# A change to a kernel

A Trainium2 kernel in Tile. Each change is traced through the code before it is run; then its result is given, and at the end why.

## The inputs

From the reference program:

~~~python
kernel_name = 'mk_conv_attn_hybrid_d2_conv_nchw256_8f0463'
~~~

The reference program's inputs, by name, type and shape:

~~~text
x: float32 [8, 256, 32, 32]
L0_conv_q_w: float32 [256, 256]
L0_conv_kv_w: float32 [512, 256]
L0_conv_proj_w: float32 [256, 256]
L0_conv_proj_b: float32 [256]
L0_conv_norm_w: float32 [256]
L0_conv_norm_b: float32 [256]
L0_conv_global_tokens: float32 [256]
L0_conv_ln1_w: float32 [1]
L0_conv_ln1_b: float32 [1]
L0_conv_gqk_w: float32 [512, 256]
L0_conv_gqk_b: float32 [512]
L0_conv_dconv_w: float32 [4, 256, 1, 3, 3]
L0_conv_dconv_b: float32 [4, 256]
L1_attn_Wq: float32 [256, 256]
L1_attn_bq: float32 [256]
L1_attn_Wk: float32 [256, 256]
L1_attn_bk: float32 [256]
L1_attn_Wv: float32 [256, 256]
L1_attn_bv: float32 [256]
L1_ffn_Wr: float32 [256, 8]
L1_ffn_br: float32 [8]
L1_ffn_W1: float32 [8, 256, 256]
L1_ffn_b1: float32 [8, 256]
L1_ffn_g1: float32 [8, 256]
L1_ffn_be1: float32 [8, 256]
L1_ffn_m1: float32 [8, 256]
L1_ffn_v1: float32 [8, 256]
L1_ffn_W2: float32 [8, 256, 256]
L1_ffn_b2: float32 [8, 256]
L1_ffn_g2: float32 [8, 256]
L1_ffn_be2: float32 [8, 256]
L1_ffn_m2: float32 [8, 256]
L1_ffn_v2: float32 [8, 256]
L1_ffn_Wo: float32 [8, 256, 256]
L1_ffn_bo: float32 [8, 256]
~~~

## The kernel

This version passes the check below. Parts that the changes do not touch are left out, as marked.

~~~python
from contextlib import ExitStack
from functools import partial
import concourse.bass as bass
import concourse.tile as tile
from concourse import mybir
from concourse._compat import with_exitstack
F32 = mybir.dt.float32
I32 = mybir.dt.int32
AF = mybir.ActivationFunctionType
ALU = mybir.AluOpType
AX = mybir.AxisListType
PSUM = bass.MemoryType.PSUM
DRAM = bass.MemoryType.DRAM
P = 128
C = 256
HW = 1024
HEADS = 8
DH = 32
SIDES = (32, 16, 11, 5)
OFFS = (0, 1024, 1280, 1401)
NK = 1426
NKC = 12
NT = 25
NS = (0, 528, 781, 836)
NE = 8
# ... lines 26 to 32 stand in the diff
MARGIN = 1.5
LATE = 3.0
AHEAD = {"DVE": 4.0, "ACT": 2.0, "POOL": 1.0, "SP": 10.0}
NEAR = {"DVE": 1.5, "ACT": 2.0, "POOL": 1.0, "SP": 10.0}
OWN = {"pt", "p1"}
BUFS = {"sm": 2, "sx": 1}
AHEAD3 = 3
SUMMED = 4
PACE2 = 8.0
NBOUND = 64
NSTAGED = 64
LIMIT = 1e12
ALL_CHUNKS = [(i * P, min(P, NK - i * P)) for i in range(NKC)]
KEY_CHUNKS = [*ALL_CHUNKS[:-2], (OFFS[2], OFFS[3] - OFFS[2]), (OFFS[3], NT)]
KEY_SLICES = [(0, 512), (512, 512), (1024, 402)]
MAP_SLICES = [(0, 512), (512, 512), (1280, 146)]
K_ID, K_GRP, K_ONE, K_S11, K_S5, K_HEAD, K_I32, K_SEL, K_END = 0, 128, 256, 384, 505, 530, 658, 690, 706
V_NW, V_NB, V_PB, V_GLO, V_GB, V_LW, V_LB, V_DW, V_DB, V_END = 0, 2, 4, 6, 8, 12, 13, 14, 86, 94
class Kit:
    def __init__(self, nc):
        self.nc = nc
        self.n = 0
    def tile(self, pool, shape, tag, bufs=None, slot=None):
        self.n += 1
        if slot is not None:
            return pool.tile(shape, F32, tag=f"{tag}.{slot}", name=f"{tag}_{self.n}", bufs=1)
        return pool.tile(shape, F32, tag=tag, name=f"{tag}_{self.n}", bufs=bufs)
    def rstd(self, out, var, eps):
        nc = self.nc
        nc.vector.tensor_scalar(out, var, eps, None, ALU.add)
        nc.gpsimd.tensor_tensor(out, out, self.mhalf[: out.shape[0], 0:1].to_broadcast(out.shape), ALU.pow)
    def layernorm(self, src, dst, n, eps, work, psum, affine=None):
        nc = self.nc
        for s0 in range(0, n, 512):
            w = min(512, n - s0)
            a, d = src[:, :, s0 : s0 + w], dst[:, :, s0 : s0 + w]
            mean = self.tile(psum, [P, 512], "sm")
            for k in range(2):
                nc.tensor.matmul(mean[:, :w], lhsT=self.inv, rhs=a[:, k, :], start=k == 0, stop=k == 1)
            nc.vector.tensor_tensor(d, a, mean[:, None, :w].to_broadcast([P, 2, w]), ALU.subtract)
# ... lines 73 to 77 left out
            tiles = [(t, min(P, w - t)) for t in range(0, w, P)]
            full = sum(tw == P for _, tw in tiles)
            var = self.tile(psum, [P, 512], "sm")
            for i, (t, tw) in enumerate(tiles):
# ... lines 82 to 86 left out
            self.rstd(r[:, :full], var[:, :full], eps)
            if full < len(tiles):
                tw = tiles[-1][1]
                self.rstd(r[:tw, full : full + 1], var[:tw, full : full + 1], eps)
            diag = self.tile(work, [P, 4, P], "diag")
            nc.gpsimd.tensor_tensor(
                diag[:, :full, :],
                self.ident[:, None, :].to_broadcast([P, full, P]),
                r[:, :full].unsqueeze(2).to_broadcast([P, full, P]),
                ALU.mult,
            )
            if full < len(tiles):
                nc.gpsimd.tensor_tensor(
                    diag[:tw, full, :], self.ident[:tw, :], r[:tw, full : full + 1].to_broadcast([tw, P]), ALU.mult
# ... lines 101 to 104 left out
            rb = self.tile(psum, [P, 512], "sm")
# ... lines 106 to 108 left out
            if full < len(tiles):
# ... lines 110 to 112 left out
            nc.vector.tensor_tensor(d, d, rb[:, None, :w].to_broadcast([P, 2, w]), ALU.mult)
# ... lines 114 to 123 left out
def chain(*gens):
    for g in gens:
        yield from g
def layer0_general(tc, kit, nb, x, t1, consts, consts8, vecs, q_t, kv_t, proj_t, gqk_t):
    nc = tc.nc
    T = kit.tile
    with ExitStack() as ctx:
        wp = ctx.enter_context(tc.tile_pool(name="w0", bufs=1))
        work = ctx.enter_context(tc.tile_pool(name="work0", bufs=1))
# ... lines 133 to 138 left out
        def weight(src, tag, width):
            w = T(wp, [P, 2, width], tag)
            nc.scalar.dma_start(w, src.rearrange("(k p) f -> p k f", p=P))
# ... lines 142 to 156 left out
        ident, grp, head = kit.ident, con[:, K_GRP : K_GRP + P], con[:, K_HEAD : K_HEAD + P]
# ... lines 158 to 167 left out
        nc.vector.tensor_tensor(
            glo,
            con[:, K_SEL : K_SEL + 16].rearrange("p (c h) -> p c h", c=2),
            vec[:, V_GLO : V_GLO + 2].unsqueeze(2).to_broadcast([P, 2, HEADS]),
# ... lines 172 to 221 left out
        def prepare_keys(b):
            xt = xs[b]
            st = T(work, [P, 2, 2, 6], "st")
            mv = T(work, [P, 2, 2], "mv")
            for k in range(2):
                for h in range(2):
                    nc.vector.bn_stats(st[:, k, h, :], xt[:, k, h * 512 : (h + 1) * 512])
                nc.vector.bn_aggr(mv[:, k, :], st[:, k, :, :].rearrange("p h s -> p (h s)"))
# ... lines 230 to 244 left out
            kit.rstd(gr, gv[:, 0:2], 1e-5)
# ... lines 246 to 271 left out
            nc.gpsimd.tensor_tensor(
                flat, flat, con[:, None, K_S11 : K_S11 + 121].to_broadcast([P, 2, 121]), ALU.mult
# ... lines 274 to 285 left out
            nc.vector.tensor_tensor(flat, flat, con[:, None, K_S5 : K_S5 + 25].to_broadcast([P, 2, 25]), ALU.mult)
# ... lines 287 to 296 left out
        def transpose_values(b):
            acc = vs.pop(b)
            for i in range(0, NKC, 2):
                ps = T(psum, [P, 512], "sm")
                part = ALL_CHUNKS[i : i + 2]
                for u, (k0, w) in enumerate(part):
                    for c in range(2):
                        o = u * C + c * P
                        nc.tensor.transpose(ps[:w, o : o + P], acc[:, c, k0 : k0 + w], ident)
                whole = [part] if part[-1][1] == P else [part[:1], part[1:]]
                u = 0
                for group in whole:
                    w, g = group[0][1], len(group)
                    src = ps[:w, u * C : (u + g) * C].rearrange("p (a j d) -> p a j d", j=2, d=DH)
                    dst = vext[:w, i + u : i + u + g].rearrange("p u a s d -> p (u a) s d")
                    nc.vector.tensor_copy(dst[:, :, 0, :], src[:, :, 0, :])
                    nc.scalar.copy(dst[:, :, 2, :], src[:, :, 1, :])
                    u += g
        def global_token(b):
# ... lines 316 to 335 left out
            for kc, (k0, w) in enumerate(ALL_CHUNKS):
                nc.tensor.transpose(ps[:w, kc * 8 : kc * 8 + 8], pg[:, k0 : k0 + w], ident[:HEADS, :HEADS])
# ... lines 338 to 367 left out
            kit.rstd(v, v, 1e-5)
# ... lines 369 to 389 left out
            nc.vector.tensor_tensor(
                wk,
                con[:, None, K_I32 : K_I32 + DH].to_broadcast([P, 2, DH]),
                wv[:, 2:4].unsqueeze(2).to_broadcast([P, 2, DH]),
# ... lines 394 to 400 left out
            nc.vector.tensor_tensor(
                wa,
                ps[:, :64].rearrange("p (c w) -> p c w", c=2),
                wv[:, 0:2].unsqueeze(2).to_broadcast([P, 2, DH]),
# ... lines 405 to 408 left out
            nc.vector.tensor_tensor(wa, wa, r.unsqueeze(2).to_broadcast([P, 2, DH]), ALU.subtract)
# ... lines 410 to 413 left out
            nc.vector.tensor_tensor(wa, wa, rs.unsqueeze(2).to_broadcast([P, 2, DH]), ALU.mult)
            bd = T(work, [P, 2, P], "bd")
            for c in range(2):
                nc.vector.tensor_tensor(
                    bd[:, c, :].rearrange("p (h w) -> p h w", h=4),
                    head.rearrange("p (h w) -> p h w", h=4),
                    wa[:, c : c + 1, :].to_broadcast([P, 4, DH]),
# ... lines 421 to 426 left out
            for c in range(2):
                nc.tensor.transpose(ps[:, c * P : (c + 1) * P], bd[:, c, :], ident)
# ... lines 429 to 446 left out
        qaug, atts = {}, {}
# ... lines 448 to 462 left out
        def row_maxima(n):
# ... lines 464 to 482 left out
            nc.tensor.transpose(ps[:16, :P], nm, ident)
# ... lines 484 to 488 left out
        def attend(n, background, steps):
# ... lines 490 to 492 left out
            for half in range(2):
                sl = slice(half * 512, half * 512 + 512)
                pv = T(psum, [P, 512], "pv")
                late = None
# ... lines 497 to 505 left out
                for kc, (k0, w) in enumerate(ALL_CHUNKS):
# ... lines 507 to 514 left out
                    if late is not None:
                        values(*late)
                    late = kc, w, pt
                    advance(background, steps)
                values(*late)
                nc.vector.tensor_copy(av[:, sl], pv)
            return av
        def finish(n, av):
            b, pair = divmod(n, 4)
            if pair == 0:
                atts[b] = T(work, [P, 2, HW], "att")
            if pair % 2 == 0:
                atts[b, "q"] = T(work, [P, 8, 4, DH], "attq")
            aq = atts[b, "q"]
            ps = T(psum, [P, 8, 4, DH], "sc")
            for qt in range(8):
                nc.tensor.transpose(
                    ps[:, qt].rearrange("p s d -> p (s d)"), av[:, qt * P : (qt + 1) * P], ident
                )
            r = T(work, [P, 8, 2], "attr")
            nc.vector.reciprocal(r, ps[:, :, 1:3, 0])
            a0 = 2 * (pair % 2)
            nc.vector.tensor_tensor(
                aq[:, :, a0 : a0 + 2, :], ps[:, :, 0::3, :], r.unsqueeze(3).to_broadcast([P, 8, 2, DH]), ALU.mult
            )
            if pair % 2:
                ps = T(psum, [P, HW], "sc")
                for qt in range(8):
                    nc.tensor.transpose(
                        ps[:, qt * P : (qt + 1) * P], aq[:, qt].rearrange("p s d -> p (s d)"), ident
                    )
                nc.scalar.copy(atts[b][:, pair // 2, :], ps)
            if pair < 3:
                return
            att, mt, xt = atts[b], mts.pop(b), xs.pop(b)
            for m in range(2):
                ps = T(psum, [P, HW], "sc")
                for half in range(2):
                    sl = slice(half * 512, half * 512 + 512)
                    for c in range(2):
                        nc.tensor.matmul(
                            ps[:, sl],
                            lhsT=mt[:, c, m * P : (m + 1) * P],
                            rhs=att[:, c, sl],
                            start=c == 0,
                            stop=c == 1,
                        )
                nc.vector.scalar_tensor_tensor(
                    xt[:, m, :], ps, vec[:, V_PB + m : V_PB + m + 1], xt[:, m, :], ALU.add, ALU.add
                )
            nc.gpsimd.dma_start(t1[b], xt)
            if b + 2 < nb:
                xs[b + 2] = load_x(b + 2)
# ... lines 568 to 576 left out
        for n in range(4 * nb):
# ... lines 578 to 586 left out
            if done is not None:
                finish(*done)
            if pair == 0:
                ahead = (prepare_keys(b + 1),) if b + 1 < nb else ()
                background = chain(global_token(b), *ahead)
            elif pair == 2:
                background = prepare_values(b + 1) if b + 1 < nb else chain()
# ... lines 594 to 596 left out
        finish(*done)
class Flow:
# ... lines 599 to 616 left out
    def __init__(self, tc, kit):
# ... lines 618 to 621 left out
        self.ready, self.read, self.writer, self.reader, self.slots, self.open = {}, {}, {}, {}, {}, set()
        self.pe = self.Engine(self, "PE", nc.tensor)
        self.ve = self.Engine(self, "DVE", nc.vector)
# ... lines 625 to 635 left out
        self.credit, self.port = [0.0, 0.0], 0.0
    def tile(self, pool, shape, tag, bufs=1):
# ... lines 638 to 648 left out
    def drop(self, *tiles):
        self.held.difference_update(map(self.key, tiles))
# ... lines 651 to 658 left out
    def cost(self, engine, op, out, ins):
        n = 1
        for s in (out.shape if op != "bn_stats" else ins[0].shape)[1:]:
# ... lines 662 to 778 left out
        return [f"{name}/{i}" for i in range(len(cut) - 1) if cut[i] < a.offset + a.free_size() and a.offset < cut[i + 1]]
    def spawn(self, gen, rank):
        thread = [gen, next(gen, None), rank]
        if thread[1] is not None:
            at = next((i for i, t in enumerate(self.threads) if t[2] > rank), len(self.threads))
            self.threads.insert(at, thread)
        return thread
    def landed(self, name):
        return self.ready.get(name, 0.0) + LATE * (self.writer.get(name) == "DMA")
    def runnable(self, need, rank=0):
        engine, tiles, tag = need
        if engine is None:
            return tiles()
        at = max([self.landed(n) for t in tiles for n in self.keys(t)], default=0.0)
        pe = self.now["PE"]
        if engine == "PE":
            until = max(pe, self.free("sc") - 0.5)
# ... lines 796 to 802 stand in the diff
        now = self.now[engine]
        return now <= pe + AHEAD[engine] if at <= now + 0.3 else at <= pe + NEAR[engine]
    def resume(self, thread):
        pe = self.now["PE"]
        thread[1] = next(thread[0], None)
        if thread[1] is None:
            self.threads = [t for t in self.threads if t is not thread]
        self.credit[thread[2] >= FILLER] -= self.now["PE"] - pe
    def step(self, pace=None):
        self.closed = pace is None
        if pace is not None:
            for i in range(2):
                self.credit[i] = min(self.credit[i] + pace[i], CAP[i] * pace[i])
        while True:
            thread = next((t for t in self.threads if self.runnable(t[1], t[2])), None)
            if thread is None:
                return
            self.resume(thread)
    def finish(self, done):
        while not done():
            self.credit, self.closed = [1.0, 1.0], False
            thread = next((t for t in self.threads if t[1][0] is None and self.runnable(t[1])), None)
            self.resume(thread or min((t for t in self.threads if self.possible(t[1])), key=self.start))
    def start(self, thread):
        engine, tiles, tag = thread[1]
        at = max([self.ready.get(n, 0.0) for t in tiles for n in self.keys(t)], default=0.0)
# ... lines 829 to 832 left out
def attention(tc, kit, f, outer, ended, nb, consts, x, t1, t2, hn, bounds, vecs, q_t, kv_t, proj_t, gqk_t, wqk, wqkv, vecs1, w1_d, w1c, gate_d, wrc, vecs2, bnvec, w2_d, h2d, between, pre, held):
    nc = tc.nc
    with ExitStack() as ctx:
        l1, shared = outer
        wp = ctx.enter_context(tc.tile_pool(name="w0", bufs=1))
        work = ctx.enter_context(tc.tile_pool(name="work0", bufs=1))
        psum = ctx.enter_context(tc.tile_pool(name="psum0", bufs=1, space=PSUM))
        def T(pool, shape, tag, bufs=1):
            return f.tile(pool, shape, tag, bufs=bufs)
        def small():
            if f.also and f.free("sx") < min(map(f.end, f.slots.get("sm", [None]))):
                return T(psum, [P, 512], "sx")
            return T(shared, [P, 512], "sm", bufs=2)
# ... lines 846 to 853 left out
        def weight(src, tag, width, pool=wp):
            w = T(pool, [P, 2, width], tag)
            nc.scalar.dma_start(w, src.rearrange("(k p) f -> p k f", p=P))
# ... lines 857 to 869 left out
        ident, grp = kit.ident, con[:, K_GRP : K_GRP + P]
# ... lines 871 to 892 left out
        def rstd(out, var, eps, scale=1.0):
            f.ve.tensor_scalar(out, var, scale, eps, ALU.mult, ALU.add)
            f.pool.tensor_tensor(out, out, kit.mhalf[: out.shape[0], 0:1].to_broadcast(out.shape), ALU.pow)
        def mix():
            y = T(wp, [P, 2], "gy")
            f.ve.tensor_copy(y, vec[:, V_LB : V_LB + 1].to_broadcast([P, 2]))
# ... lines 899 to 901 left out
            ps = small()
# ... lines 903 to 916 left out
            f.ve.tensor_tensor(
                wk,
                heads[:, None, P:].to_broadcast([P, 2, DH]),
                wv[:, 2:4].unsqueeze(2).to_broadcast([P, 2, DH]),
# ... lines 921 to 923 left out
            ps = small()
# ... lines 925 to 927 left out
            f.ve.tensor_tensor(
                wa,
                ps[:, :64].rearrange("p (c w) -> p c w", c=2),
                wv[:, 0:2].unsqueeze(2).to_broadcast([P, 2, DH]),
# ... lines 932 to 935 left out
            f.ve.tensor_tensor(wa, wa, r.unsqueeze(2).to_broadcast([P, 2, DH]), ALU.subtract)
# ... lines 937 to 943 left out
            f.ve.tensor_tensor(wa, wa, rs.unsqueeze(2).to_broadcast([P, 2, DH]), ALU.mult)
            bd = T(l1, [P, 2, P], "rec1")
            for c in range(2):
                f.ve.tensor_tensor(
                    bd[:, c, :].rearrange("p (h w) -> p h w", h=4),
                    head.rearrange("p (h w) -> p h w", h=4),
                    wa[:, c : c + 1, :].to_broadcast([P, 4, DH]),
# ... lines 951 to 953 left out
            ps = small()
            for c in range(2):
                f.pe.transpose(ps[:, c * P : (c + 1) * P], bd[:, c, :], ident)
# ... lines 957 to 960 left out
            ps = small()
# ... lines 962 to 972 left out
            ps = small()
# ... lines 974 to 992 left out
        todo, done, read, freed, key_parts, normalised = [], [], [2], [0], [0], [0]
        def pe(*tiles, tag=None):
            return "PE", tiles, tag
        def ve(*tiles):
            return "DVE", tiles, None
        def act(*tiles, tag=None):
            return "ACT", tiles, tag
        def pool(*tiles):
            return "POOL", tiles, None
        def sp(*tiles):
            return "SP", tiles, None
        def until(cond):
            return None, cond, None
# ... lines 1006 to 1009 left out
        def hold():
            yield until(lambda: not pooling)
            pooling.append(True)
        def halve(p, small_p):
# ... lines 1014 to 1021 left out
            halved.append(small_p)
# ... lines 1023 to 1029 left out
        def small_maps(b, c):
            yield until(lambda: len(convolved) >= 2 * b - 2 + c + 1)
            t = smaps[b, c] = T(work, [P, NS[3]], f"small{c}")
# ... lines 1033 to 1035 left out
            f.spawn(join(b, c), 1)
        def join(b, c):
            yield until(lambda: counts[b, c] == 4 and (b == 0 or {(b - 1, 0), (b - 1, 1)}.issubset(marks)))
# ... lines 1039 to 1050 left out
        def copy_small(ps, b, c, keys):
            for s in (2, 3):
                n = SIDES[s]
                src = ps[:, OFFS[s] - OFFS[2] : OFFS[s] - OFFS[2] + n * n]
                f.act.activation(level(smaps[b, c], s, keys), src.rearrange("p (h w) -> p h w", w=n), AF.Copy)
# ... lines 1056 to 1059 left out
        def maps(b, xp):
            for m in (2, 3, 0, 1):
                c = m % 2
                yield until(
# ... lines 1064 to 1067 left out
                for s0, w in MAP_SLICES:
                    if s0 >= HW:
                        if m >= 2:
                            yield from small_maps(b, c)
                        f.spawn(counted(halve(p, level(smaps[b, c], 1, m < 2)), b, c), 1)
                    src = source(xp, s0, w)
                    yield pe(src, tag="sm")
                    ps = small()
                    for k in range(2):
                        f.pe.matmul(
                            ps[:, :w],
                            lhsT=kvw[:, k, m * P : (m + 1) * P],
                            rhs=src[:, k, :],
# ... lines 1081 to 1094 left out
                todo.append((c, p, acc))
# ... lines 1096 to 1102 left out
        def first_diagonals():
# ... lines 1104 to 1106 left out
            for c in range(2):
                yield act(vec, mid)
                f.act.activation(middle[:, c, :], ident, AF.Copy, scale=mid[:, c * 4 : c * 4 + 1])
                for i, tap in enumerate((0, 1, 2, 3, 5, 6, 7, 8)):
                    yield act(vec)
                    f.act.activation(rest[:, 8 * c + i, :], ident, AF.Copy, scale=dw(c, 0, tap))
        def first_maps(xp):
# ... lines 1114 to 1128 left out
            ]:
                if s0 == HW:
                    yield until(lambda: pooled)
# ... lines 1132 to 1135 left out
                src = source(xp, s0, w)
                yield pe(src, tag="sm")
                ps = small()
                for k in range(2):
                    f.pe.matmul(
                        ps[:, :w],
                        lhsT=kvw[:, k, m * P : (m + 1) * P],
                        rhs=src[:, k, :],
# ... lines 1144 to 1154 left out
                if s0 == 512:
                    f.spawn(counted(halve(p, level(smaps[0, c], 1, m < 2)), 0, c), 0)
                    large.append(("map", m))
                if (m, s0) == (1, 512):
                    f.spawn(first_keys(0), 1)
                    f.spawn(queries(0, xp[0]), 3)
                    f.spawn(first_keys(1), 5)
        def first_keys(half):
            n = SIDES[0]
            middle, rest = first["diag"]
            for m in range(2):
# ... lines 1166 to 1168 left out
                ps = small()
# ... lines 1170 to 1183 left out
            large.append(("keys", half))
# ... lines 1185 to 1196 left out
        def small_taps(b):
            for c in range(2):
                yield until(lambda: (b, c) in joined)
                for s in range(1, 4):
                    yield from taps(c, s, smaps[b, c], joined[b, c])
                convolved.append((b, c))
        def first_taps():
            for m in (2, 3):
                yield until(lambda: ("map", m) in large)
                yield from taps(m - 2, 0, *first[m])
                large.append(("values", m))
                read[0] += 1
            yield from small_taps(0)
            done.extend(first[m][1] for m in (2, 3, 0, 1))
        def convolve():
            for b in range(1, nb):
                for m in range(4 * b, 4 * b + 4):
                    yield until(lambda: len(todo) > m)
                    c, p, acc = todo[m]
                    yield from taps(c, 0, p, acc)
                    read[0] += 1
                    done.append(acc)
                yield from small_taps(b)
        def statistics(st, n, eps, mean=None):
            var = T(l1, [P, n], f"var{n}")
            dev = T(l1, [P, n], f"dev{n}")
            if mean is not None:
                f.ve.tensor_tensor(mean, st[:, :, 1], st[:, :, 4], ALU.add)
            f.ve.tensor_tensor(dev, st[:, :, 1], st[:, :, 4], ALU.subtract)
# ... lines 1226 to 1232 stand in the diff
            chunks = KEY_CHUNKS[k0 : k0 + 4]
            if keys is not None:
                chunks = [(o + keys * d, w) for (o, w), d in zip(((0, P), (P, P), (528, 121), (781, 25)), (272, 272, 132, 30))]
            st = T(work, [P, 4, 6], "tst", bufs=2)
            f.pool.memset(st, 1.0)
            for i in range(0, 4, 2):
                span = slice(chunks[i][0], chunks[i][0] + 2 * P) if keys is None else slice(None)
                yield pe(*(acc[:, span] for acc in accs), tag="sm")
                ps = small()
                for u, (o0, w) in enumerate(chunks[i : i + 2]):
                    for c in range(2):
                        o = u * C + c * P
                        f.pe.transpose(ps[:w, o : o + P], accs[c][:, o0 : o0 + w], ident)
                if chunks[i + 1][1] == P:
                    f.act.activation(dst[:, i : i + 2, :], ps.rearrange("p (u c) -> p u c", u=2), AF.Copy)
                else:
# ... lines 1249 to 1251 left out
            for u, (_, w) in enumerate(chunks):
                f.ve.bn_stats(st[:w, u, :], dst[:w, u, :])
            yield ve(st)
            mean = T(work, [P, 4], "tmean", bufs=3)
            r = statistics(st, 4, 1e-5, mean)
# ... lines 1257 to 1264 left out
        def pool_levels(xi, xl):
# ... lines 1266 to 1300 left out
            f.ve.tensor_tensor(flat, flat, con[:, None, K_S5 : K_S5 + 25].to_broadcast([P, 2, 25]), ALU.mult)
            pooling.clear()
            pooled.append(True)
        def prepare(b):
            if b:
                yield until(lambda: len(asked) == 4)
            xi = xs.pop(b) if b in xs else load_x(b)
            st = T(work, [P, 2, 2, 6], "st")
            mv = T(work, [P, 2, 2], "mv")
            for k in range(2):
                yield ve(xi[:, k, :])
                for h in range(2):
                    f.ve.bn_stats(st[:, k, h, :], xi[:, k, h * 512 : (h + 1) * 512])
                f.ve.bn_aggr(mv[:, k, :], st[:, k, :, :].rearrange("p h s -> p (h s)"))
            mean, var = mv[:, :, 0], mv[:, :, 1]
            yield pe(mv, tag="sm")
            gm = small()
# ... lines 1318 to 1326 left out
            gv = small()
# ... lines 1328 to 1330 left out
            rstd(gr, gv[:, 0:2], 1e-5)
# ... lines 1332 to 1337 left out
            if b == 0:
                f.spawn(pool_levels(xi, xl), 2)
# ... lines 1340 to 1350 left out
        def queries(b, xi):
            for c in range(2):
                if b == 0:
                    qs[b, c] = T(work, [P, HW], "q", bufs=2)
                for half in range(2):
# ... lines 1356 to 1360 left out
                    ps = small()
# ... lines 1362 to 1373 left out
                    else:
                        asked.append((c, half))
        def fetch_queries():
            for b in range(1, nb):
                for c in range(2):
                    yield until(lambda: made[0] > b and turn[0] >= 2 * b - 1 + c)
                    q = qs[b, c] = T(work, [P, HW], "q", bufs=2)
                    f.sp.dma_start(q, hn[b][:, c])
        def value_tokens(b, g):
            if g == 2:
                yield until(lambda: len(convolved) >= 2 * b + 2 and (b == 0 or spent[0] >= 4 * b))
# ... lines 1385 to 1387 left out
            else:
                yield until(lambda: {("values", 2), ("values", 3)}.issubset(large))
# ... lines 1390 to 1399 left out
        def key_tokens(b, g):
            if g == 2:
                yield until(lambda: len(convolved) >= 2 * b + 2)
# ... lines 1403 to 1405 left out
            else:
                yield until(lambda: ("keys", g) in large)
# ... lines 1408 to 1411 left out
            for c in range(2):
                if g == 0:
                    yield until(lambda: turn[0] >= 2 * b - 2 + c)
# ... lines 1415 to 1417 left out
                ps = small()
                for u, (_, tw) in enumerate(KEY_CHUNKS[4 * g : 4 * g + 4]):
                    f.pe.transpose(ps[:, u * P : u * P + tw], kt[:tw, u, c * P : (c + 1) * P], ident[:tw, :tw])
# ... lines 1421 to 1426 left out
        def keys_and_values(b):
            yield until(lambda: b == 0 or len(done) >= 4 * b + 2 and turn[0] >= 2 * b - 2)
            vts[b] = {}
            for g in range(3):
                f.spawn(value_tokens(b, g), 2)
            if b:
                yield until(lambda: {0, 1}.issubset(vts[b]))
                freed[0] += 1
                yield until(lambda: len(done) >= 4 * b + 4)
            for g in range(2):
                yield from key_tokens(b, g)
            if b == 0:
                yield until(lambda: {0, 1}.issubset(vts[b]))
# ... lines 1440 to 1498 left out
        def sums(n, pairs):
            rows = [P] * (NKC // 2 - 1) + [KEY_CHUNKS[NKC - 2][1]]
            if n < SUMMED:
                yield until(lambda: normalised[0] == n)
                total = None
                for i in range(NKC // 2):
                    yield until(lambda: len(pairs) > i)
# ... lines 1506 to 1518 left out
            for i in range(1, NKC // 2):
                yield until(lambda: len(pairs) > i)
# ... lines 1521 to 1525 left out
            yield until(lambda: normalised[0] == n)
            yield pe(pairs[0], tag="sm")
            total = small()
# ... lines 1529 to 1534 left out
        def normalise(b, c, sl, total, n):
            att = atts[b, c][:, sl]
# ... lines 1537 to 1543 left out
            f.ve.transpose(turned, two[:, 16:].to_broadcast([P, 16, DH]))
            f.ve.tensor_tensor(att, att, rec, ALU.mult)
            normalised[0] += 1
            if c and sl.start:
                f.spawn(project(b), 1)
            yield act(two)
            f.act.activation(T(work, [P, 32, 1], "bin"), two, AF.Copy, accum_out=hi[:, column[n] : column[n] + 1])
        def project(b):
            if b == nb - 1:
                yield until(lambda: f.vacant("pt"))
                last = T(work, [P, 2, HW], "pt", bufs=6)
                f.sp.dma_start(last, x[b].rearrange("(k p) n -> p k n", p=P))
            for m in range(2):
                for half in range(2):
                    sl = slice(half * 512, half * 512 + 512)
                    xt = last[:, m, sl] if b == nb - 1 else T(work, [P, 512], "xr")
                    yield pe(atts[b, 0], atts[b, 1], xt, tag="sm")
                    ps = small()
                    for c in range(2):
                        f.pe.matmul(
                            ps, lhsT=mt[:, c, m * P : (m + 1) * P], rhs=atts[b, c][:, sl], start=c == 0, stop=c == 1
                        )
                    if b == nb - 1:
                        yield ve(ps, xt)
                        f.ve.scalar_tensor_tensor(xt, ps, bias[:, m : m + 1], xt, ALU.add, ALU.add)
                    else:
                        yield act(ps)
                        f.act.activation(xt, ps, AF.Identity, bias=bias[:, m : m + 1])
                        yield pool(xt)
                        f.pool.dma_start(out=t1[b][:, m, sl], in_=xt, accum_op=ALU.add)
            if b == nb - 1:
                f.sp.dma_start(t1[b], last)
                f.drop(last)
# ... lines 1577 to 1603 stand in the diff
                rb = small()
                f.pe.matmul(
                    rb[:, : m * P], lhsT=kit.ones, rhs=diag.rearrange("p t q -> p (t q)"), start=True, stop=True
                )
# ... lines 1608 to 1621 stand in the diff
                    ps = small()
                    for u in range(2):
                        tok = slice((2 * g + u) * P, (2 * g + u + 1) * P)
                        for k in range(2):
                            f.pe.matmul(
                                ps[:, u * C : (u + 1) * C], lhsT=t[:, k, tok], rhs=wv[:, k, :], start=k == 0, stop=k == 1
                            )
                    f.act.activation(v[:, 2 * g : 2 * g + 2, :], ps.rearrange("p (u c) -> p u c", u=2), AF.Copy)
                for n in range(4):
                    q = slice(n * C, n * C + C)
                    if n % 2 == 0:
                        y = T(l1, [P, 2, 512], "y")
                        for m in range(2):
                            yield pe(t, tag="sm")
                            ps = small()
                            for k in range(2):
# ... lines 1638 to 1646 left out
                    for g in range(4):
                        yield until(lambda: 16 * b + 4 * n + g < 4 * taken[0] + 6)
                        yield pe(y, tag="sm")
                        ps = small()
# ... lines 1651 to 1660 left out
                        p1.append(T(l1, [P, 2, C], "p1", bufs=6))
                        f.act.activation(p1[g], ps.rearrange("p (u c) -> p u c", u=2), AF.Exp, scale=SCALE1)
                    probabilities.append((b, q, p1, v))
        def outputs():
            for i in range(4 * nb):
                yield until(lambda: len(probabilities) > i)
                b, q, p1, v = probabilities[i]
                yield until(lambda: scaled[0] >= i - 1)
                res = T(l1, [P, 2, C], "res", bufs=2)
                f.sp.dma_start(res, t1[b][:, :, q])
                s = T(l1, [P, 2, C], "s")
                yield ve(*p1[:2])
                f.ve.tensor_tensor(s, p1[0], p1[1], ALU.add)
                for g in range(2, 4):
                    yield ve(p1[g])
                    f.ve.tensor_tensor(s, s, p1[g], ALU.add)
                f.ve.tensor_tensor(s[:, 0, :], s[:, 0, :], s[:, 1, :], ALU.add)
                yield pe(s, tag="sm")
                ps = small()
                f.pe.matmul(ps[:, :C], lhsT=kit.ones, rhs=s[:, 0, :], start=True, stop=True)
                yield ve(ps)
                parts = T(l1, [P, 8, DH], "turn1")
                f.ve.transpose(parts.rearrange("p j i -> p (j i)"), ps[:, :C])
                rec = T(l1, [P, C], "rec1")
                two = T(l1, [P, 16, 1], "two1")
# ... lines 1686 to 1691 stand in the diff
                    for kc in range(8):
                        if kc % 4 == 0 and (m or kc):
                            yield pe()
                        f.pe.matmul(
                            ps[:, m * C : (m + 1) * C],
                            lhsT=v[:, kc, m * P : (m + 1) * P],
                            rhs=p1[kc // 2][:, kc % 2, :],
                            start=kc == 0,
# ... lines 1700 to 1705 stand in the diff
                f.ve.tensor_tensor(m2, m2, rec[:, None, :].to_broadcast([P, 2, C]), ALU.mult)
                for m in range(2):
                    f.ve.scalar_tensor_tensor(res[:, m, :], m2[:, m, :], gb[:, m : m + 1], res[:, m, :], ALU.add, ALU.add)
                f.sp.dma_start(t2[b][:, :, q], res)
                f.spawn(norm(b, q, res), 5)
                n = 8 * (i // 4) + 4 + i % 4
                yield act(two)
                f.act.activation(T(l1, [P, 16, 1], "bin1"), two, AF.Copy, accum_out=lo[:, n : n + 1])
        scaled = [0]
        def norm(b, q, o):
            yield from scale_tokens(o, C)
            f.sp.dma_start(hn[b][:, :, q], o)
            scaled[0] += 1
            written[0] += 1
            ended[0] = written[0] // 4
        def centred(cm, src, width, dst):
            yield pe(src, cm, tag="sm")
            ps = small()
            for m in range(2):
                for k in range(2):
                    f.pe.matmul(
                        ps[:, m * width : (m + 1) * width],
                        lhsT=cm[:, k, m * P : (m + 1) * P],
                        rhs=src[:, k, :],
# ... lines 1730 to 1734 left out
        def weights1():
# ... lines 1736 to 1742 left out
            for k in range(2):
                for m in range(2):
                    f.ve.tensor_scalar(
                        cm[:, k, m * P : (m + 1) * P], ident, float(k == m), 1.0 / C, ALU.mult, ALU.subtract
                    )
            yield pe(raw, tag="sm")
            ps = small()
# ... lines 1750 to 1769 left out
            ps = small()
# ... lines 1771 to 1781 left out
            f.ve.tensor_copy(u0, ps[:, 0:2].unsqueeze(2))
            yield from centred(cm, u0, 1, gu.unsqueeze(2))
# ... lines 1784 to 1787 left out
            for i in range(2):
# ... lines 1789 to 1792 left out
                rstd(s, v_, 1e-3)
# ... lines 1794 to 1811 left out
            ready.append(True)
# ... lines 1813 to 1817 left out
        def experts_ahead():
            yield until(lambda: made[0] == nb and key_parts[0] == 3 * nb)
# ... lines 1820 to 1832 left out
            while True:
# ... lines 1834 to 1837 left out
                if projected[0] == nb or len(held["todo"]) < 3:
                    return
                held["todo"].pop(0)
                for layer in range(2):
                    out = T(work, [P, 2, 512], "acc", bufs=3)
                    for m in range(2):
                        if layer or m:
                            yield pe(h, tag="sm")
                        ps = small()
# ... lines 1847 to 1859 left out
                            bias=bnvec[:, o + 2 * NE : o + 2 * NE + 1],
                            scale=bnvec[:, o : o + 1],
                        )
                    h = out
                f.sp.dma_start(h2d[i], h)
                pre.add(i)
                t = i // NE + 2
                if i % NE and t < 6 and ended[0] > t:
                    fetch(t)
        def unit(b, c, sl, n, pairs):
            total = yield from sums(n, pairs)
            yield from normalise(b, c, sl, total, n)
        atts = {}
        f.spawn(chain(*map(keys_and_values, range(nb))), 2)
        f.spawn(first_diagonals(), 3)
        f.spawn(chain(first_taps(), convolve()), 7)
# ... lines 1876 to 1882 stand in the diff
        order = [*range(8), NKC - 1, *range(8, NKC - 1)]
        steps = [
            (b, c, half, kc)
            for b in range(nb)
            for c in range(2)
            for half in range(2)
            for kc in order
            if kc < NKC - 1 or c + half == 0
        ]
        units = 0
        pts = {}
        for i in range(len(steps) + 1):
            if i < len(steps):
                b, c, half, kc = steps[i]
                sl = slice(half * 512, half * 512 + 512)
                if kc % 4 == 0:
                    f.finish(lambda: key_parts[0] > 3 * b + kc // 4)
                if (half, kc) == (0, 0):
                    f.finish(lambda: (b, c) in qs and (b or (c, 0) in asked))
                    turn[0] = 2 * b + c
                    atts[b, c] = T(work, [P, HW], "att", bufs=2)
                if kc == NKC // 2 and b < nb - 1:
                    f.sp.dma_start(t1[b][:, c, sl], x[b, c * P : (c + 1) * P, sl])
                if b == 0 and kc == 0:
                    f.finish(lambda: (c, half) in asked)
                if kc == NKC - 1:
                    f.finish(lambda: key_parts[0] > 3 * b + 2 and (b, 1) in qs and (b or len(asked) == 4))
                    tail_scores(b)
                else:
                    f.finish(lambda: f.vacant("pt"))
                    pts[i] = scores(b, c, sl, kc)
                f.step()
            if i and steps[i - 1][3] < NKC - 1:
                b1, c1, half1, kc1 = steps[i - 1]
                if kc1 == 0:
                    pv = T(psum, [P, 512], "pv")
                    pairs = []
                    sl1 = slice(half1 * 512, half1 * 512 + 512)
                    f.spawn(unit(b1, c1, sl1, units, pairs), 0)
                    units += 1
                f.finish(lambda: kc1 // 4 in vts[b1])
                values(b1, c1, kc1, pts[i - 1], pv)
                spent[0] += kc1 == 3
                if kc1 % 2:
                    f.drop(pts[i - 1])
                    add(kc1, pts.pop(i - 1), pts[i - 2])
                    pairs.append(pts.pop(i - 2))
                if kc1 == NKC - 2:
                    u = 2 * c1 + half1
                    tail_values(b1, u, pv)
                    pairs.append(pts.pop(i - 1))
                    tail_add(u, pairs[-1])
                    f.finish(lambda: projected[0] >= b1)
                    f.act.activation(atts[b1, c1][:, sl1], pv, AF.Copy)
            if i < len(steps):
                f.step((PACE, PACE1))
        f.columns, f.keep = False, None
        f.finish(lambda: projected[0] == nb)
        f.finish(lambda: aside[1] is None)
        f.also.clear()
        f.finish(lambda: f.free("sx") < NEVER)
def layer1_general(tc, kit, nb, t1, t2, hn, wqkv, vecs1):
    nc = tc.nc
    T = kit.tile
    with ExitStack() as ctx:
        wp = ctx.enter_context(tc.tile_pool(name="w1", bufs=1))
        work = ctx.enter_context(tc.tile_pool(name="work1", bufs=1))
        psum = ctx.enter_context(tc.tile_pool(name="psum1", bufs=2, space=PSUM))
        def load(b):
            t = T(work, [P, 2, HW], "t", bufs=2)
            nc.sync.dma_start(t, t1[b])
            return t
# ... lines 1955 to 1976 left out
        for b in range(nb):
# ... lines 1978 to 2004 left out
            if b + 1 < nb:
                gens.append(before(b + 1))
            background = chain(*gens)
            def probabilities(qt):
# ... lines 2009 to 2019 left out
                st = T(work, [P, 4], "st", bufs=2)
                nc.vector.tensor_reduce(st[:, 0:1], ps, AX.X, ALU.max, negate=True)
                nc.vector.tensor_scalar(st[:, 1:2], st[:, 0:1], SCALE1, None, ALU.mult)
                p = T(work, [P, HW], "p", bufs=2)
                nc.scalar.activation(p, ps, AF.Exp, bias=st[:, 1:2], scale=SCALE1, accum_out=st[:, 2:3])
                nc.vector.reciprocal(st[:, 3:4], st[:, 2:3])
                nc.vector.tensor_scalar(p, p, st[:, 3:4], None, ALU.mult)
                return p
            def transposed(qt, p, pt):
                ps = T(psum, [P, 8, P], "sc")
                for kc in range(8):
                    nc.tensor.transpose(ps[:, kc, :], p[:, kc * P : (kc + 1) * P], kit.ident)
# ... lines 2032 to 2049 left out
            late = None
            for qt in range(8):
# ... lines 2052 to 2055 left out
                if late is not None:
                    output(*late)
                    late = None
                if qt % 2:
                    late = qt // 2, pt
                p = ahead
                advance(background, 4)
            output(*late)
            advance(background, 10**6)
        advance(after(nb - 1), 10**6)
def experts(tc, kit, nb, t2, hn, h2d, w1c, w2_d, wo_d, bnvec, bo_d, gate_d, wrc, consts8, gtd, out, f, outer, ended, early, pre, held):
    with ExitStack() as ctx:
        l1, shared = outer
        wp = ctx.enter_context(tc.tile_pool(name="w2", bufs=1))
        work = ctx.enter_context(tc.tile_pool(name="work2", bufs=1))
        psum = ctx.enter_context(tc.tile_pool(name="psum2", bufs=1, space=PSUM))
        wg = early.enter_context(tc.tile_pool(name="wg", bufs=1, side="right"))
        T = f.tile
        xs = {}
        def load(tile_i):
            half, b = divmod(tile_i, nb)
            f.finish(lambda: ended[0] > b)
# ... lines 2078 to 2104 left out
        def gates():
# ... lines 2106 to 2130 left out
            f.ve.tensor_tensor(gate, gate, br[:, None, :].to_broadcast([P, 8, NE]), ALU.add)
            red = T(wg, [P, 8], "red")
            f.ve.tensor_reduce(red, gate, AX.X, ALU.max)
            f.ve.tensor_tensor(gate, gate, red.unsqueeze(2).to_broadcast([P, 8, NE]), ALU.subtract)
# ... lines 2135 to 2139 left out
            f.ve.tensor_tensor(gate, gate, red.unsqueeze(2).to_broadcast([P, 8, NE]), ALU.mult)
            for half in range(2):
                yield "PE", (gate,), "sm"
                ps = T(shared, [P, 512], "sm", bufs=2)
                for ft in range(4):
                    f.pe.transpose(ps[:NE, ft * P : (ft + 1) * P], gate[:, 4 * half + ft, :], kit.ident)
# ... lines 2146 to 2156 left out
            gated.append(added)
# ... lines 2158 to 2162 left out
        def half(dst, wt, e, src, s, c, m):
            ps = bank()
            for k in range(2):
                f.pe.matmul(ps, lhsT=wt[:, k, m * P : (m + 1) * P], rhs=src[:, k, :], start=k == 0, stop=k == 1)
# ... lines 2167 to 2217 left out
        def sums(banks, tag, bufs):
# ... lines 2219 to 2225 left out
            f.ve.tensor_tensor(c[:, 0::2, :], p1.to_broadcast([P, 2, C]), p26, ALU.add)
            f.ve.tensor_tensor(u, c[:, 2:3, :].to_broadcast([P, 2, C]), p57, ALU.add)
# ... lines 2228 to 2230 left out
        late, stored, made = [], set(pre), set(pre)
        def flush():
            while late:
                late.pop()()
        def layer7(e, w, s, src, t, first, tag, bufs, then):
            banks = [bank() for _ in range(4)]
            products(banks, w[e], s[e], src, t, True, True)
# ... lines 2238 to 2242 left out
            late.append(relu)
# ... lines 2244 to 2258 left out
        def second(i, staged):
# ... lines 2260 to 2264 left out
            src = h1s.pop(i)
# ... lines 2266 to 2271 left out
            if i in tms:
                layer7(e, w2, s2, src, tms.pop(i), 2, "h2", 6, then)
            else:
                h = T(work, [P, 2, 512], "h2", bufs=6)
                for m in range(2):
                    half(h, w2[e], e, src, 2, 3, m)
# ... lines 2278 to 2285 left out
        f.spawn(gates(), 7)
# ... lines 2287 to 2324 left out
        f.finish(lambda: gated)
# ... lines 2326 to 2330 left out
        def spread(e, sl):
            gb[e] = T(wp3, [P, 1, 512], f"gate{e}")
            f.sp.dma_start(gb[e][:, 0, :], gtd[e : e + 1, sl].to_broadcast([P, 512]))
# ... lines 2334 to 2336 left out
        def weigh(i, eng=f.ve):
# ... lines 2338 to 2343 left out
            f.ve.tensor_tensor(h, h, gb[e].to_broadcast([P, 2, 512]), ALU.mult)
# ... lines 2345 to 2413 left out
):
    nc = tc.nc
    nb = x.shape[0]
    kit = Kit(nc)
    T = kit.tile
# ... lines 2419 to 2422 left out
    kit.ident = con[:, K_ID : K_ID + P]
# ... lines 2424 to 2437 left out
        l1 = early.enter_context(tc.tile_pool(name="l1", bufs=1, side="right"))
# ... lines 2439 to 2458 left out
    T = kit.tile
# ... lines 2460 to 2464 left out
        ps = T(psum, [P, 2], "chk")
        nc.tensor.matmul(ps, lhsT=kit.ones, rhs=tot, start=True, stop=True)
# ... lines 2467 to 2532 left out
def kernel(**inputs):
# ... lines 2534 to 2537 left out
    for name, a in _layout(inputs).items():
        arrays[f"in_{name}_dram"] = a
        args.append(nc.dram_tensor(f"in_{name}_dram", a.shape, mybir.dt.from_np(a.dtype), kind="ExternalInput").ap())
    nb = arrays["in_x_dram"].shape[0]
    args.append(nc.dram_tensor("out_0_dram", (nb, C, HW), F32, kind="ExternalOutput").ap())
# ... lines 2543 to 2546 left out
~~~

## The check

Each version is built for the chip and then run in the instruction-level simulator with its race detector on. The run must end, and the outputs must be finite and agree with the reference within bounds. A version can fail by a data race, a semaphore race, a deadlock, NaN or inf, wrong values, a read of memory that it has not written, or a refusal by the build. The simulator fills memory that was never written with NaN and refuses most reads of bytes that still belong to an earlier tile. Tile gives a tile its slot at its first write; tiles of one tag take their slots in the order in which the code first writes them, while other ready work may be reordered; a deadlock over slots is found when the kernel is built.

## Change 1, to the kernel above

~~~diff
--- before.py
+++ after.py
@@ -26,7 +26,8 @@
 SCALE0 = DH ** -0.5
 SCALE1 = C ** -0.5
 FILLER = 5
-PACE = 4.0
+SPARE = 9
+PACE = 1.2
 PACE1 = 2.0
 CAP = (1.5, 1.5)
 NEVER = 1e9
@@ -796,7 +797,7 @@
             slot = self.free(tag) if tag is not None else 0.0
             return (
                 not self.closed
-                and (self.credit[rank >= FILLER] > 0 or pe < until - 0.5)
+                and (rank < SPARE and self.credit[rank >= FILLER] > 0 or pe < until - 0.5)
                 and at + MARGIN <= until
                 and slot <= until
             )
@@ -1226,7 +1227,7 @@
             f.ve.tensor_tensor(var, st[:, :, 2], st[:, :, 5], ALU.add)
             f.ve.tensor_tensor(dev, dev, dev, ALU.mult)
             f.ve.scalar_tensor_tensor(var, dev, C / 4.0, var, ALU.mult, ALU.add)
-            r = T(l1, [P, n], f"rstd{n}", bufs=3)
+            r = T(l1, [P, n], f"rstd{n}", bufs=5 if n == 4 else 3)
             rstd(r, var, eps, 1.0 / C)
             return r
         def by_tokens(accs, dst, k0, keys=None):
@@ -1577,27 +1578,28 @@
             projected[0] += 1
         def scale_tokens(src, n):
             tiles = n // P
-            st = T(l1, [P, tiles, 6], f"st{tiles}")
-            for g in range(0, tiles, 2):
-                yield pe(src, tag="sm")
-                ps = small()
-                for u in range(2):
-                    for c in range(2):
-                        o = u * C + c * P
-                        f.pe.transpose(ps[:, o : o + P], src[:, c, (g + u) * P : (g + u + 1) * P], ident)
-                yield ve(ps)
-                for u in range(2):
-                    f.ve.bn_stats(st[:, g + u, :], ps[:, u * C : (u + 1) * C])
-            yield ve(st)
-            r = statistics(st, tiles, 1e-5)
-            for g in range(0, tiles, 4):
-                m = min(4, tiles - g)
+            m = min(4, tiles)
+            def measure(a):
+                st = T(l1, [P, m, 6], f"st{m}", bufs=8 // m if tiles > m else 1)
+                for g in range(a, a + m, 2):
+                    yield pe(src, tag="sm")
+                    ps = small()
+                    for u in range(2):
+                        for c in range(2):
+                            o = u * C + c * P
+                            f.pe.transpose(ps[:, o : o + P], src[:, c, (g + u) * P : (g + u + 1) * P], ident)
+                    yield ve(ps)
+                    for u in range(2):
+                        f.ve.bn_stats(st[:, g - a + u, :], ps[:, u * C : (u + 1) * C])
+                yield ve(st)
+                return statistics(st, m, 1e-5)
+            def apply(g, r):
                 yield pool(r)
                 diag = T(l1, [P, m, P], f"diag{m}")
                 f.pool.tensor_tensor(
                     diag,
                     ident[:, None, :].to_broadcast([P, m, P]),
-                    r[:, g : g + m].unsqueeze(2).to_broadcast([P, m, P]),
+                    r.unsqueeze(2).to_broadcast([P, m, P]),
                     ALU.mult,
                 )
                 yield pe(diag, tag="sm")
@@ -1608,14 +1610,30 @@
                 yield ve(rb)
                 d = src[:, :, g * P : (g + m) * P]
                 f.ve.tensor_tensor(d, d, rb[:, None, : m * P].to_broadcast([P, 2, m * P]), ALU.mult)
+            r = yield from measure(0)
+            if tiles == m:
+                yield from apply(0, r)
+                return
+            applied = []
+            def first_half():
+                yield from apply(0, r)
+                applied.append(True)
+            f.spawn(first_half(), 6)
+            late = yield from measure(m)
+            yield until(lambda: applied)
+            yield from apply(m, late)
         projected, taken, written, probabilities = [0], [0], [0], []
+        scaling, later = [0], []
         def layer1():
             for b in range(nb):
                 yield until(lambda: projected[0] > b and ready)
                 t = T(l1, [P, 2, HW], "t")
                 f.sp.dma_start(t, t1[b])
                 yield from scale_tokens(t, HW)
-                yield until(lambda: written[0] >= 4 * b)
+                scaling[0] = b + 1
+                if later:
+                    later[0][2] = FILLER
+                yield until(lambda: taken[0] >= 4 * b)
                 v = T(l1, [P, 8, C], "v")
                 for g in range(4):
                     yield pe(t, tag="sm")
@@ -1686,6 +1704,8 @@
                 f.ve.tensor_copy(two[:, :8], parts[:, :, 0:1])
                 f.ve.reciprocal(two[:, 8:], parts[:, :, 0:1])
                 f.ve.transpose(rec.rearrange("p (j i) -> p j i", i=DH), two[:, 8:].to_broadcast([P, 8, DH]))
+                if i % 4 in (3,) and scaling[0] <= b + 1 < nb:
+                    later[0][2] = SPARE
                 yield pe(*p1, v, tag="sm")
                 ps = small()
                 for m in range(2):
@@ -1700,6 +1720,7 @@
                             stop=kc == 7,
                         )
                 taken[0] += 1
+                later[0][2] = FILLER
                 f.drop(*p1)
                 yield ve(ps, rec)
                 m2 = ps.rearrange("p (m q) -> p m q", m=2)
@@ -1876,7 +1897,7 @@
         f.spawn(fetch_queries(), 0)
         f.spawn(chain(*map(prepare, range(nb))), 4)
         f.finish(lambda: key_parts[0] > 0)
-        f.spawn(chain(mix(), weights1(), outputs()), 5)
+        later.append(f.spawn(chain(mix(), weights1(), outputs()), 5))
         f.spawn(layer1(), 6)
         aside = f.spawn(experts_ahead(), 8)
         f.columns, f.keep = True, small
~~~

### Trace

1. The diff, hunk by hunk.
- Constants: `SPARE = 9` is new, and `PACE` goes from 4.0 to 1.2. Both affect tracing order only.
- `runnable`: a PE thread of rank 9 or more runs only when `pe < until - 0.5`.
- `statistics`: tag `rstd4` in pool `l1` gets `bufs=5`, and the other sizes keep 3.
- `scale_tokens`: split into `measure` and `apply`. Tags `st8`, `var8`, `dev8` and `rstd8` disappear. For `n = HW` the tags are `st4` (bufs 2), `var4`, `dev4`, `rstd4` and `diag4`, and a new thread `first_half` runs at rank 6.
- `layer1`: sets `scaling`, resets the rank of `later[0]`, and waits on `taken[0]` instead of `written[0]` before it allocates `v`.
- `outputs`: sets its own rank to `SPARE` before the value matmuls and back to `FILLER` after them.
- Spawn: the thread of `outputs` is kept in `later`.

2. Shapes in `scale_tokens`.
- For `HW`: `tiles = 8`, `m = 4`, and `st` has `bufs = 8 // 4 = 2`. `measure(0)` runs g = 0, 2 and writes `st[:, 0..3]` from tokens 0 to 511. `measure(4)` runs g = 4, 6 with index `g - a + u` = 0..3, from tokens 512 to 1023.
- `r` is [P, 4] and is broadcast to [P, 4, P]. `apply(0)` scales `src[:, :, 0:512]`, and `apply(4)` scales 512:1024.
- For `C`: `tiles = 2`, `m = 2`, and the conditional gives `bufs = 1`. `measure(0)` and `apply(0)` run, then the function returns.
- Every column of `st` is written on all 128 partitions before `statistics` reads it. The operands and engines are unchanged, and for `diag` GpSimd still reads only the SBUF tiles `ident` and `r`.

3. Do the two halves touch the same bytes of `t`? `first_half` rewrites tokens 0:512 while `measure(4)` transposes tokens 512:1024, so the ranges are disjoint. The statistics of each half are read before that half is scaled, because `apply` needs the `r` that comes from those reads. `yield until(lambda: applied)` places `apply(m, late)` after `apply(0, r)`. The projections in `layer1` are therefore traced after both scalings. The closure's `r` is not rebound, since the second result is named `late`.

4. Tag `diag4` has one slot. The first `diag` is written by GpSimd and read by the `rb` matmul inside `apply(0)`. `applied.append(True)` follows that matmul. The second `T(l1, [P, m, P], "diag4")` comes only after the `until`, so its slot has no reader still to be traced. With `tiles = 2`, `diag2` and `st2` are used as before.

5. Tags `var4` and `dev4`, one slot each, are now shared between `by_tokens` and `layer1`. `statistics` contains no yield. Allocation, writes, reads and `rstd(r, var, ...)` are traced in one block, so two callers cannot interleave inside it. The last reader of `var` is the `tensor_scalar` on VectorE, ahead of the next block's write on the same queue. That order cannot form a cycle.

6. Tag `rstd4` has 5 slots. Can more than 5 be live at once?
- `by_tokens` callers are three `value_tokens` threads and one `key_tokens` sequence, and they worked with 3 slots.
- `layer1` adds at most two, `r` and `late`, which makes 3 + 2 = 5.
- The slots run short if `late` stays unread while 5 further `rstd4` tiles are written and no other slot comes free. Between its write and its read lie only the end of `first_half` and a `yield pool(r)`. That span would need five `by_tokens` calls, each with transposes and gated by `turn`, `done` and `convolved`.
- Where `by_tokens` reads `r` (lines 1257 to 1264) and how `Flow.tile` picks slots (638 to 648) are left out.
- All `rstd4` allocations come from this one line, so `bufs` is 5 for every one of them.

7. The wait changes from `written` to `taken`. What did the old wait protect?
- `v` has one slot. The readers of batch b−1's `v` are the matmuls in `outputs` for i = 4(b−1) to 4b−1, and `taken[0] += 1` follows each group.
- For b = 1, `taken[0] >= 4` means all four groups on batch 0's `v` are traced before the new `v` is allocated. For b = 0 the wait passes at once, and the last batch behaves like b = 1.
- `hn` is shared, so the order of its accesses matters. `layer1(b)` has no printed write to `hn`. `norm` writes `hn[b-1]`, and `fetch_queries` reads `hn[b]` for queries well before `projected[0] > b`.
- `res` has 2 slots and is still guarded by `scaled[0] >= i - 1`.
- `p1` has 6 slots and is still guarded by `16 * b + 4 * n + g < 4 * taken[0] + 6`. For b = 1, n = 0, g = 3 this reads 19 < 22.
- The remaining `norm` of batch b−1 now overlaps `layer1(b)`. They share `sm` PSUM tiles through `small()`, and they use different statistics tags (size 2 against size 4).
The weaker wait still covers the one buffer allocated right after it.

8. Can rank `SPARE` stall the tracing?
- At i = 3 and b = 0, `scaling[0]` is 1. The chain `1 <= 1 < nb` holds, so the rank becomes 9.
- The thread then runs in `step` only when PE is idle. `finish` picks among possible threads by `start`, without any printed use of rank.
- `resume` indexes `credit[thread[2] >= FILLER]`, which is index 1 for both 5 and 9.
- The rank returns to 5 either when `layer1` ends the next scaling or after the matmuls.
- Scaling of batch 1 needs `projected[0] > 1` and the `t` slot. It does not need `taken`, so the two threads do not wait on each other.
- A pause at `yield pe()` can keep one `sm` tile with its accumulation open. `small()` hands out separate tiles, so no other group shares that bank. `runnable` checks `self.free(tag)`, whose body is left out.
- For the last batch, `b + 1 < nb` is false and the rank stays 5.

9. Is `later[0]` filled in time? `f.spawn` runs the chain only to its first yield, in `mix()` or `weights1()`, and `later.append` follows. `outputs` reaches `later[0]` only after `probabilities` has an entry from `layer1`, which is spawned on the next line. The list holds the thread by then.

10. Space in `l1`, unpadded, per partition. Removed: `st8` 192 B, `var8` and `dev8` 32 B each, and `rstd8` 3 × 32 B. Added: `st4` 2 × 96 B and `rstd4` 2 × 16 B. The total does not grow.

11. `PACE = 1.2` gives ranks under 5 less PE credit per step, so background threads are traced later. The printed data orders rest on `until` and `f.finish` conditions and not on pace. Tile supplies the semaphores from the traced accesses.

12. Weighing. No printed line gives a wrong index, an unwritten read or an illegal operand. The riskiest new access is the earlier write of `v`, which `yield until(lambda: taken[0] >= 4 * b)` closes. The remaining risk is a slot deadlock on `rstd4` or `sm` under the new tracing order, and the lines that decide it are partly left out. The forecast is a pass.

Verdict before the run: it passes the check (chance of passing: 77 in 100).

### Result

The version read memory that it had not written, or went out of bounds.

~~~text
RuntimeError: Attempt to read data for sbuf tensor att_572_2395 (id: 272) accessed memory that's potentially conflicting with
  - att_272_678 (line 60, id: 90)
~~~

## Trying a fix

The message says that a read of `att_572_2395` met bytes that still belong to `att_272_678`, so that part of the newer "att" tile had not been written. The first write of a half is `f.act.activation(atts[b1, c1][:, sl1], pv, AF.Copy)`, yet `pairs.append(pts.pop(i - 1))` comes before it, with `f.finish(lambda: projected[0] >= b1)` between them. The sixth pair lets `sums` end, and `normalise` then runs `f.ve.tensor_tensor(att, att, rec, ALU.mult)` inside that `finish`. `PACE = 1.2` leaves `project(0)` likely untraced there at b1 = 1, so the `finish` has threads to resume; before, it likely returned at once. The repair must keep threads from running between the sixth pair and the copy. The copy cannot precede the wait, which gets `project`'s reads of the older tile traced first, so the wait moves ahead of the append.

~~~diff
--- before.py
+++ after.py
@@ -1952,7 +1952,7 @@
                     u = 2 * c1 + half1
                     tail_values(b1, u, pv)
+                    f.finish(lambda: projected[0] >= b1)
                     pairs.append(pts.pop(i - 1))
                     tail_add(u, pairs[-1])
-                    f.finish(lambda: projected[0] >= b1)
                     f.act.activation(atts[b1, c1][:, sl1], pv, AF.Copy)
             if i < len(steps):
~~~

With five pairs visible, the current `unit` cannot reach `normalise` during the wait. The awaited `project(b1 - 1)` depends only on earlier units, whose pairs are complete, so the wait can end. No tile is added; the last "pt" tile is merely kept through the `finish`, before `tail_add`. The remaining risk is a second ordering or slot fault under the new pace, in `Flow` or `tail_add`, whose bodies are left out. A pass is likely. Chance of passing: 80 in 100.

The patched version passed the check.

The run confirms the order: the patched version passed, though it was not run on a chip. The patch cures the fault. It gives up tracing the `sums` of the sixth pair inside the wait. "The repair must keep threads from running" is too strong: an `until` in `normalise` that waits for the copy would also do. "`Flow` or `tail_add`, whose bodies are left out" is false for `Flow`, whose `runnable`, `resume`, `step` and `finish` are largely printed.

## Why change 1 failed

The deciding rule is that Tile derives dependencies from traced order, so a read that is traced before its tile's write gets no wait on that write. The simulator then refuses bytes that still belong to an earlier tile.

Before the change these lines stood in the same order. What protected them was likely that the condition of `finish` already held, so that it resumed nothing. No run isolates which hunk delayed `project(0)`; that it was the pace is inferred.

By the code, a chip would be harmed too: the Copy would overwrite the product with unnormalised `pv` (not run).

The trace in hindsight. The forecast was wrong. Step 11 closed the pace change with "The printed data orders rest on `until` and `f.finish` conditions and not on pace", and it did not go through those orders. It assumed that every `f.finish` only guards. The printed `finish` also resumes other threads whenever its condition is false.

No step visited the main loop's `kc1 == NKC - 2` block. Asking there what runs when `projected[0] >= b1` is false for b1 = 1 would have shown the fault, since no printed condition in `sums` or `normalise` waits for the Copy. Parts of both bodies are left out, among them lines 1537 to 1543, so the absence of such a wait there is inferred from the message and from the patched run.

Step 12 therefore ranked the wrong access as riskiest, and its "No printed line gives ... an unwritten read" is false. The counts in steps 2, 7 and 10 hold. The slot deadlock that step 12 feared on `rstd4` or `sm` did not occur, and the patched version keeps those lines.

To carry over. When a change alters the pace or ranks of a trace-time thread scheduler, visit each call that resumes threads and assume its condition is false. Check whether a consumer has already been released while its producer's write is traced only after that call.
